# A change to a kernel

A Trainium2 kernel in raw Bass. Each change is traced through the code before it is run; then its result is given, and at the end why.

## The inputs

From the reference program:

~~~python
kernel_name = 'mk_xattn_ffn_d4_seqx_r4_7d67ff'
~~~

The reference program's inputs, by name, type and shape:

~~~text
x: float32 [8, 256, 256]
ctx_1024: float32 [8, 256, 256]
mask_BxS2_bk0: bool [8, 256]
L0_xattn_rms_scale: float32 [256]
L0_xattn_q_w: float32 [4, 256, 64]
L0_xattn_kv_w: float32 [2, 1, 256, 64]
L0_xattn_out_w: float32 [4, 64, 256]
L0_ffn_Wg: float32 [256, 8]
L0_ffn_W1: float32 [8, 256, 512]
L0_ffn_b1: float32 [8, 512]
L0_ffn_W2: float32 [8, 512, 256]
L0_ffn_b2: float32 [8, 256]
L1_xattn_Wq: float32 [256, 256]
L1_xattn_bq: float32 [256]
L1_xattn_Wk: float32 [256, 256]
L1_xattn_bk: float32 [256]
L1_xattn_Wv: float32 [256, 256]
L1_xattn_bv: float32 [256]
L1_xattn_Wo: float32 [256, 256]
L1_xattn_bo: float32 [256]
L1_ffn_gate_W: float32 [256, 8]
L1_ffn_gate_b: float32 [8]
L1_ffn_W1: float32 [8, 256, 512]
L1_ffn_b1: float32 [8, 512]
L1_ffn_W2: float32 [8, 512, 256]
L1_ffn_b2: float32 [8, 256]
L1_ffn_ln_gamma: float32 [256]
L1_ffn_ln_beta: float32 [256]
L2_xattn_ig_kernel: float32 [768, 4]
L2_xattn_ig_bias: float32 [4]
L2_xattn_fg_kernel: float32 [768, 4]
L2_xattn_fg_bias: float32 [4]
L2_xattn_outnorm_weight: float32 [4, 64]
L2_ffn_W_r: float32 [256, 256]
L2_ffn_W_k: float32 [256, 256]
L2_ffn_W_v: float32 [256, 256]
L2_ffn_mu_r: float32 [256]
L2_ffn_mu_k: float32 [256]
L3_xattn_Wq: float32 [256, 256]
L3_xattn_bq: float32 [256]
L3_xattn_Wk: float32 [256, 256]
L3_xattn_bk: float32 [256]
L3_xattn_Wv: float32 [256, 256]
L3_xattn_bv: float32 [256]
L3_xattn_Wo: float32 [256, 256]
L3_xattn_bo: float32 [256]
L3_ffn_router_w: float32 [8, 256]
L3_ffn_router_b: float32 [8]
L3_ffn_W: float32 [8, 256, 512]
L3_ffn_V: float32 [8, 256, 512]
L3_ffn_W_out: float32 [8, 512, 256]
~~~

## The kernel

This version passes the check below. Parts that the changes do not touch are left out, as marked.

~~~python
from contextlib import ExitStack
import numpy as np
import concourse.bass as bass
from concourse import mybir
F32 = mybir.dt.float32
BF16 = mybir.dt.bfloat16
I32 = mybir.dt.int32
U32 = mybir.dt.uint32
U8 = mybir.dt.uint8
ALU = mybir.AluOpType
ACT = mybir.ActivationFunctionType
AX = mybir.AxisListType
P = 128
B, S, D = 8, 256, 256
TPB = S // P
NT = B * TPB
# ... lines 17 to 22 left out
CAPACITY = 512
# ... lines 24 to 45 left out
class Chain:
    def __init__(self, eng, sem, base=0):
        self.eng, self.sem, self.base, self.n = eng, sem, base, 0
# ... lines 49 to 54 left out
def layer_norm_stats(vector, X, stats, moments, var_eps, stats_done, ready, eps=LN_EPS):
    for t in range(NT):
        vector.bn_stats(stats[:, t, :], X[:, t, :]).then_inc(stats_done, 1)
    for t in range(NT):
        vector.wait_ge(stats_done, t + 1)
        vector.bn_aggr(moments[:, t, :], stats[:, t, :]).then_inc(stats_done, 1)
    vector.wait_ge(stats_done, 2 * NT)
    vector.tensor_scalar(var_eps[:, :], moments[:, :, 1], eps, None, ALU.add).then_inc(ready, 1)
def layer_norm_root(pool, G, rstd, var_eps, var_ready, rstd_ready):
    pool.wait_ge(var_ready, 1)
    pool.tensor_tensor(rstd[:, :], var_eps[:, :], G.mhalf(NT), ALU.pow).then_inc(rstd_ready, 1)
def over_batches(eng, front, pair, pairs, finish):
    def body(b, q, before, after):
        for g in range(pairs):
# ... lines 69 to 71 left out
            if after is not None and g in front:
                front[g](after, 1 - q)
# ... lines 74 to 82 left out
    for piece in finish.values():
        piece(B - 1, 1)
# ... lines 85 to 91 stand in the diff
    BEHIND = 3
    LAST = PAIRS * B
    X, PS, name = G.X, G.PS, layer + "_"
    w, vec, w_landed = G.weights["w_" + layer], G.weights["v_" + layer], G.landed[layer]
    with ExitStack() as ctx:
# ... lines 97 to 100 left out
        ctxT = sb("ctxT", [P, 2, DC, S])
        stats, moments, var_eps, rstd = G.stats, G.moments, G.var_eps, sb("rstd", [P, NT])
        xn, xnT = sb("xn", [P, TPB, D]), sb("xnT", [P, DC, S])
# ... lines 104 to 114 left out
        xn_ready, xT_done, xnT_ready = sem("xn_ready"), sem("xT_done"), sem("xnT_ready")
        k_done, k_ready, q_done, q_ready = sem("k_done"), sem("k_ready"), sem("q_done"), sem("q_ready")
        v_done, v_ready = sem("v_done"), sem("v_ready")
# ... lines 118 to 122 left out
        encT_done, encT_ready, out_done = sem("encT_done"), sem("encT_ready"), sem("out_done")
        bo_added, added = sem("bo_added"), sem("added")
        bq, bk = vec[:, 0:2 * DC], vec[:, 2 * DC:4 * DC]
        bv, bo = vec[:, 4 * DC:4 * DC + D], vec[:, 4 * DC + D:4 * DC + 2 * D]
        ps_x, ps_q, ps_o, ps_m = PS[0], PS[1], PS[6], PS[7]
        ps_s, ps_t = [PS[2], PS[3]], [PS[4], PS[5]]
        block = ctx.enter_context(nc.Block())
        def place(i):
            return i // 8, i // 4 % 2, 32 * (i % 4)
        @block.sync
        def _(sync):
            for b in range(B):
                after(sync, v_done, b - 1)
                sync.dma_start(ctxT[:, b % 2, :, :], ctx_t[b].rearrange("(c p) n -> p c n", p=P)).then_inc(ctx_landed[b % 2], 16)
        @block.gpsimd
        def _(pool):
# ... lines 139 to 154 stand in the diff
            act.mul(nbq[:, :], bq, -0.25)
            act.mul(q_scale[:, 0:1], G.const("even16"), -0.25)
            act.mul(q_scale[:, 1:2], G.const("odd16"), -0.25).then_inc(nbq_ready, 1)
            act.wait_ge(nbq_ready, 1)
            def keys(b):
                act.wait_ge(k_done, b + 1)
                after(act, t_done, HEADS * (b - 1))
# ... lines 162 to 165 left out
                ins.then_inc(k_ready, 1)
            def x_turned(b):
                act.wait_ge(xT_done, b + 1)
                after(act, q_done, b)
                act.copy(xnT[:, :, :].rearrange("p c s -> p (c s)"), ps_x[:, :]).then_inc(xnT_ready, 1)
# ... lines 171 to 188 left out
            def enc_turned(b):
                act.wait_ge(encT_done, b + 1)
                after(act, out_done, b)
                act.copy(encT[:, :, :].rearrange("p c s -> p (c s)"), ps_x[:, :]).then_inc(encT_ready, 1)
# ... lines 193 to 195 left out
            for u in range(LAST + PAIRS):
# ... lines 197 to 203 left out
                    x_turned(b + 1)
                if s == 1 and b + 1 < B:
# ... lines 206 to 211 stand in the diff
        def _(vector):
            if G.moments_made:
                vector.sem_inc(var_ready, 1)
            else:
                layer_norm_stats(vector, X, stats, moments, var_eps, stats_done, var_ready)
# ... lines 217 to 219 left out
            vector.wait_ge(w_landed, 16 * 2)
            vector.wait_ge(zeros_ready, 1)
            vector.wait_ge(ones_ready, 1)
            def values(b):
                vector.wait_ge(v_done, b + 1)
                after(vector, pv_done, 4 * (b - 1))
# ... lines 226 to 229 left out
                ins.then_inc(v_ready, 1)
# ... lines 231 to 238 left out
            def top(g):
# ... lines 240 to 242 left out
                after(vector, t_done, HEADS * (b - 1))
                vector.wait_ge(q_ready, b + 1)
                vector.tensor_tensor(q_top[:, b % 2, p, c, :], ps_m[:, 0:S], q[:, b % 2, p, c, :], ALU.add).then_inc(top_ready, 1)
            def encode(b, i):
# ... lines 247 to 249 left out
                after(vector, encT_done, b)
# ... lines 251 to 253 left out
            def add(b):
                vector.wait_ge(out_done, b + 1)
# ... lines 256 to 270 stand in the diff
                    if b:
                        encode(b - 1, 0)
# ... lines 273 to 276 left out
        def _(pe):
            ident = G.const("ident")
            pe.wait_ge(w_landed, 16 * 2)
            def turn(source, to):
                for c in range(DC):
                    for i in range(TPB):
                        ins = pe.transpose(to[:, c * S + i * P:c * S + (i + 1) * P],
                                           source[:, i, c * P:(c + 1) * P], ident)
                return ins
# ... lines 286 to 291 left out
            def project_k(b):
                pe.wait_ge(ctx_landed[b % 2], 16 * (b // 2 + 1))
                after(pe, q_ready, b + 1 if b else 0)
                project(1, ctxT[:, b % 2, :, :]).then_inc(k_done, 1)
            def turn_x(b):
                pe.wait_ge(xn_ready, b + 1)
                after(pe, encT_ready, b - 2)
                turn(xn, ps_x).then_inc(xT_done, 1)
            def project_q(b):
                pe.wait_ge(xnT_ready, b + 1)
                if b:
                    after(pe, added, b - 2)
                    after(pe, v_ready, b if b > 1 else 0)
                else:
                    pe.wait_ge(k_ready, 1)
                project(0, xnT).then_inc(q_done, 1)
            def project_v(b):
# ... lines 309 to 314 stand in the diff
                                        start=c == 0, stop=c == DC - 1)
                ins.then_inc(v_done, 1)
            def scores(u):
                t = u - BEHIND
                now, then = u < LAST, 0 <= t < LAST
                if now:
                    if u % PAIRS == 0:
                        pe.wait_ge(q_ready, u // PAIRS + 1)
                        pe.wait_ge(k_ready, u // PAIRS + 1)
                    after(pe, max_ready, 2 * u)
                if then:
                    pe.wait_ge(top_ready, t // 2 + 1)
                    after(pe, prob_ready, 2 * t)
# ... lines 328 to 354 left out
            def values(g):
                b, i = divmod(g, 4)
                pe.wait_ge(prob_ready, 4 * g + 4)
                if i == 0:
                    pe.wait_ge(v_ready, b + 1)
                after(pe, oT_ready, g)
# ... lines 361 to 365 left out
            def turn_outputs(b, i):
                pe.wait_ge(oT_ready, 4 * b + 4)
                if i == 0:
# ... lines 369 to 374 stand in the diff
            def turn_enc(b):
                pe.wait_ge(enc_ready, TPB * (b + 1))
                turn(enc, ps_x).then_inc(encT_done, 1)
# ... lines 378 to 388 stand in the diff
            project_q(0)
            for u in range(LAST + PAIRS):
# ... lines 391 to 397 left out
                    turn_x(b + 1)
                if s == 1 and b + 1 < B:
# ... lines 400 to 411 stand in the diff
def moments_step(vector, X, stats, moments, step, made, stats_done):
    if 0 <= step - 2 < NT:
        t = step - 2
        vector.wait_ge(made, t + 1)
        vector.bn_stats(stats[:, t, :], X[:, t, :]).then_inc(stats_done, 1)
    if 0 <= step - 3 < NT:
        t = step - 3
        vector.wait_ge(stats_done, max(2 * t, 1))
        vector.bn_aggr(moments[:, t, :], stats[:, t, :]).then_inc(stats_done, 1)
CAP_TILES = B * S // R + 1
REGION = CAP_TILES * R
SPARE = E * REGION
TOKENS = B * S
# ... lines 425 to 438 stand in the diff
        self.logits, self.best = sb("logits", [P, 2, TPB, E]), sb("best", [P, NT, 8])
        self.best_at = sb("best_at", [P, NT, 8], U32)
# ... lines 441 to 452 left out
        self.moments_ready, self.rstd_ready, self.xn_ready = sem("moments_ready"), sem("rstd_ready"), sem("xn_ready")
        self.xT_done, self.xT_ready, self.logits_done = sem("xT_done"), sem("xT_ready"), sem("logits_done")
        self.chosen_ready, self.counted, self.placed = sem("chosen_ready"), sem("counted"), sem("placed")
# ... lines 456 to 461 stand in the diff
        vector.wait_ge(self.chain_s, self.ran)
    def begin(self, vector):
        for k in range(self.W):
            vector.tensor_copy(self.running[:, k, :], self.G.const("region"))
        self.chain(vector, vector.memset(self.src[:, :, D:ROW], 0.0))
        self.chain(vector, vector.tensor_copy(self.src[:, :, TOK], self.G.const("token")))
    def moments_of(self, vector, b):
        for t in (TPB * b, TPB * b + 1):
            ins = vector.bn_stats(self.stats[:, t, :], self.G.X[:, t, :])
        self.chain(vector, ins)
        for t in (TPB * b, TPB * b + 1):
            ins = vector.bn_aggr(self.moments[:, t, :], self.stats[:, t, :])
        self.chain(vector, ins)
        pair = slice(TPB * b, TPB * (b + 1))
        vector.tensor_scalar(self.var_eps[:, pair], self.moments[:, pair, 1], LN_EPS, None,
                             ALU.add).then_inc(self.moments_ready, 1)
    def root(self, pool, b):
        pair = slice(TPB * b, TPB * (b + 1))
        pool.wait_ge(self.moments_ready, b + 1)
        pool.tensor_tensor(self.rstd[:, pair], self.var_eps[:, pair], self.G.mhalf(TPB), ALU.pow).then_inc(self.rstd_ready, 1)
    def normalize(self, eng, b):
        eng.wait_ge(self.rstd_ready, b + 1)
        for t in (TPB * b, TPB * b + 1):
            ins = eng.tensor_scalar(self.src[:, t, 0:D], self.G.X[:, t, :], self.moments[:, t, 0:1],
                                       self.rstd[:, t:t + 1], ALU.subtract, ALU.mult)
        ins.then_inc(self.xn_ready, 1)
    def turn(self, pe, b):
        to = self.turned_in[b % len(self.turned_in)]
        pe.wait_ge(self.xn_ready, b + 1)
        after(pe, self.xT_ready, b + 1 - len(self.turned_in))
        for c in range(DC):
            for k in range(TPB):
                ins = pe.transpose(to[:, c * S + k * P:c * S + (k + 1) * P],
                                   self.src[:, TPB * b + k, c * P:(c + 1) * P], self.G.const("ident"))
        ins.then_inc(self.xT_done, 1)
    def turned(self, act, b):
        act.wait_ge(self.xT_done, b + 1)
        after(act, self.logits_done, b - 1)
        act.copy(self.xT[:, b % 2, :, :].rearrange("p c s -> p (c s)"),
                 self.turned_in[b % len(self.turned_in)][:, :]).then_inc(self.xT_ready, 1)
# ... lines 502 to 506 left out
    def route(self, pe, b):
        to = self.small(b, "logits")
        pe.wait_ge(self.xT_ready, b + 1)
        after(pe, self.chosen_ready, b + 1 - len(self.logits_in))
        for k in range(TPB):
            for c in range(DC):
                ins = pe.matmul(to[:, k * E:(k + 1) * E], self.xT[:, b % 2, c, k * P:(k + 1) * P], self.w[:, c, :],
                                start=c == 0, stop=c == DC - 1)
        ins.then_inc(self.logits_done, 1)
    def choose(self, vector, b):
        pair, q = slice(TPB * b, TPB * (b + 1)), b % 2
        vector.wait_ge(self.logits_done, b + 1)
        after(vector, self.counted, b - 1)
        vector.tensor_tensor(self.logits[:, q, :, :], self.small(b, "logits").rearrange("p (t e) -> p t e", e=E),
                             self.bias[:, :].unsqueeze(1).to_broadcast([P, TPB, E]), ALU.add).then_inc(self.logits_read, 1)
        vector.wait_ge(self.logits_read, b + 1)
        for k in range(TPB):
            ins = vector.max(self.best[:, TPB * b + k, :], self.logits[:, q, k, :])
        self.chain(vector, ins)
        for k in range(TPB):
            ins = vector.max_index(self.best_at[:, TPB * b + k, :], self.best[:, TPB * b + k, :], self.logits[:, q, k, :])
        self.chain(vector, ins)
        self.chain(vector, vector.tensor_copy(self.expert[:, pair, :], self.best_at[:, pair, 0:2]))
        self.chain(vector, vector.tensor_tensor(self.chosen[:, q, :, 0:2, :],
                                                self.G.const("iota").unsqueeze(1).unsqueeze(1).to_broadcast([P, TPB, 2, E]),
                                                self.expert[:, pair, :].unsqueeze(3).to_broadcast([P, TPB, 2, E]), ALU.is_equal))
        vector.tensor_tensor(self.chosen[:, q, :, 2, :], self.chosen[:, q, :, 0, :], self.chosen[:, q, :, 1, :],
                             ALU.add).then_inc(self.chosen_ready, 1)
    def count(self, pe, b):
        which = slice(2, 3) if self.joint else slice(0, 2)
        of = lambda t: self.chosen[:, b % 2, t, which, :].rearrange("p k e -> p (k e)")
        n = self.W * E
        rank, total = self.small(b, "rank"), self.small(b, "total")
        before, ones = self.G.const("before"), self.G.const("ones")
        pe.wait_ge(self.chosen_ready, b + 1)
        after(pe, self.placed, b)
        pe.matmul(rank[:, 0:n], before, of(0), start=True, stop=True)
        pe.matmul(rank[:, n:2 * n], before, of(1), start=True, stop=False)
        pe.matmul(rank[:, n:2 * n], ones, of(0), start=False, stop=True)
        pe.matmul(total, ones, of(0), start=True, stop=False)
        pe.matmul(total, ones, of(1), start=False, stop=True).then_inc(self.counted, 1)
    def place(self, vector, b):
        pair, q = slice(TPB * b, TPB * (b + 1)), b % 2
        flat = lambda t: t.rearrange("p w e -> p (w e)")
        vector.wait_ge(self.counted, b + 1)
        self.chain(vector, vector.tensor_tensor(self.rank[:, :, :, :].rearrange("p t w e -> p t (w e)"),
                                                self.small(b, "rank").rearrange("p (t n) -> p t n", t=TPB),
                                                flat(self.running[:, :, :]).unsqueeze(1).to_broadcast([P, TPB, self.W * E]),
                                                ALU.add))
        vector.tensor_tensor(flat(self.running[:, :, :]), flat(self.running[:, :, :]), self.small(b, "total"),
                             ALU.add).then_inc(self.counts_read, 1)
        rank = self.rank[:, :, :, :]
        if self.joint:
            rank = rank.to_broadcast([P, TPB, 2, E])
        self.chain(vector, vector.tensor_tensor(self.picked[:, :, :, :], self.chosen[:, q, :, 0:2, :], rank, ALU.mult))
        self.chain(vector, vector.tensor_reduce(self.slot[:, pair, :], self.picked[:, :, :, :], AX.X, ALU.add))
        from_ = self.expert[:, pair, 0:1] if self.joint else self.slot[:, pair, 1:2]
        vector.tensor_copy(self.src[:, pair, TO:TO + 1], from_)
        vector.tensor_copy(self.slots[:, pair, :], self.slot[:, pair, :]).then_inc(self.placed, 1)
    def scatter(self, pool, b):
        pool.wait_ge(self.placed, b + 1)
        for t in (TPB * b, TPB * b + 1):
            for k in range(2 if self.joint else 1):
                pool.indirect_dma_start(self.G.rows[0][:, :], bass.IndirectOffsetOnAxis(self.slots[:, t, k:k + 1], 0),
                                        self.src[:, t, :], None).then_inc(self.scattered, 16)
# ... lines 572 to 574 left out
    def bound(self, vector):
        chain = lambda ins: self.chain(vector, ins)
        region = self.G.const("region").unsqueeze(1).to_broadcast([P, self.W, E])
        tiles, first = self.tiles[:, :, :], self.first[:, :, :]
        vector.wait_ge(self.counts_read, B)
        vector.tensor_copy(self.bounds[:, :, 2, :], self.running[:, :, :]).then_inc(self.ends_ready, 1)
        chain(vector.tensor_tensor(tiles, self.running[:, :, :], region, ALU.subtract))
        if self.capacity:
            chain(vector.tensor_scalar(tiles, tiles, float(self.capacity), None, ALU.min))
        chain(vector.tensor_scalar(tiles, tiles, float(R - 1), 1.0 / R, ALU.add, ALU.mult))
        chain(vector.tensor_scalar(self.tiles_i[:, :, :], tiles, -0.498, None, ALU.add))
        chain(vector.tensor_scalar(tiles, self.tiles_i[:, :, :], 1.0, None, ALU.max))
        for k in range(self.W):
            ins = vector.tensor_tensor_scan(self.first[:, k, :], self.G.const("ones")[:, 0:E], self.tiles[:, k, :], 0.0,
                                            ALU.mult, ALU.add)
        chain(ins)
        vector.tensor_copy(self.bounds[:, :, 0, :], first)
        chain(vector.tensor_tensor(first, first, tiles, ALU.subtract))
        chain(vector.scalar_tensor_tensor(out=tiles, in0=region, scalar=1.0 / R, in1=first, op0=ALU.mult, op1=ALU.subtract))
        vector.tensor_copy(self.bounds[:, :, 1, :], tiles).then_inc(self.bounds_ready, 1)
# ... lines 595 to 598 left out
class Pass:
    def __init__(self, sem, p):
        s = lambda n: sem(f"{n}{p}_")
        self.x_landed, self.xT_done, self.xT_ready = s("x_landed"), s("xT_done"), s("xT_ready")
        self.h_done, self.hT_ready = s("h_done"), [s("hT0_ready"), s("hT1_ready")]
        self.gate_ready, self.gated = s("gate_ready"), s("gated")
        self.y_done, self.y_ready, self.stored = s("y_done"), s("y_ready"), s("stored")
# ... lines 606 to 612 stand in the diff
    HALVES = ((0, 1), (2, 3))
    X, PS = G.X, G.PS
# ... lines 615 to 621 stand in the diff
        xt, xT = sb("xt", [P, ROW]), sb("xT", [P, DC, R])
        hT, gate = sb("hT", [P, HC, R]), sb("gate", [P, HC, R])
# ... lines 624 to 632 left out
        weights_landed = [sem(f"weights{q}_landed") for q in range(WB)]
# ... lines 634 to 636 left out
        added, stats_done = [sem("first_added"), sem("both_added")], sem("stats_done")
# ... lines 638 to 640 left out
        passes = [Pass(sem, p) for p in range(2 if BOOST else 1)]
# ... lines 642 to 652 left out
        def gain(pool, b):
# ... lines 654 to 656 left out
            pool.tensor_tensor(took[:, pair, 0, :], took[:, pair, 0, :],
                               gamma_beta[:, 0, :].unsqueeze(1).to_broadcast([P, TPB, D]), ALU.mult).then_inc(x_moved, 1)
            pool.wait_ge(x_moved, b + 1)
            pool.tensor_tensor(x, x, took[:, pair, 0, :], ALU.add)
        def combine(vector):
            for step in range(NT + 3):
                for behind, k in ((0, 0), (1, 1)):
# ... lines 664 to 668 left out
                    else:
                        vector.wait_ge(added[0], t + 1)
# ... lines 671 to 714 left out
        def _(sync):
            if biases is not None:
                sync.dma_start(b1[:, :, :].rearrange("p e c -> p (e c)"), biases[0]).then_inc(biases_landed, 16)
                sync.dma_start(b2[:, :, :].rearrange("p e d -> p (e d)"), biases[1]).then_inc(biases_landed, 16)
            if BOOST:
                sync.dma_start(gamma_beta[:, :, :].rearrange("p i d -> p (i d)"), affine).then_inc(affine_landed, 16)
            sync.wait_ge(rt.ends_ready, 1)
            rt.pad(sync, 0, pads[0], range(0, E, 2))
            sync.wait_ge(rt.bounds_ready, 1)
            ends = [ends_of(sync, p) for p in range(len(passes))]
            sync.wait_ge(rt.scattered, rt.all_scattered)
            for p, at in enumerate(passes):
                prime(sync, at.x_landed)
                if p:
                    sync.wait_ge(passes[0].sent, 16 + 16 * count)
                    sync.sem_inc(went_on, 1)
                def tiles(e, lo, hi):
                    sync.wait_ge(rt.padded[p][e], 16)
# ... lines 733 to 736 left out
                count = each_expert(ends[p], tiles)
                sync.wait_ge(at.x_free, PRIMED + count)
                sync.dma_start(xt[:, :], G.rows[p][0:R, :]).then_inc(at.x_landed, 16)
                sync.wait_ge(at.stored, 16 + 16 * count)
# ... lines 741 to 743 left out
            if out_rows is not None:
                for b in range(B):
                    pair = slice(TPB * b, TPB * (b + 1))
                    sync.wait_ge(added[1], TPB * (b + 1))
                    sync.dma_start(out_rows[:, pair, :], X[:, pair, :]).then_inc(out_stored, 16)
                sync.wait_ge(out_stored, 16 * B)
            sync.wait_ge(passes[-1].x_landed, PRIMED + 16 * count + 16)
            sync.sem_inc(went_on, 1)
        @block.gpsimd
        def _(pool):
            for p, at in enumerate(passes):
# ... lines 755 to 765 stand in the diff
            pool.wait_ge(rt.bounds_ready, 1)
            ends = [ends_of(pool, p) for p in range(len(passes))]
            for p, at in enumerate(passes):
                def tiles(e, lo, hi):
                    with pool.Fori(lo, hi) as j:
# ... lines 771 to 774 left out
                        if BOOST and p == 0:
# ... lines 776 to 790 left out
        def _(act):
            def load(n):
                q, e = n % WB, n % E
                for i in reversed(range(UP)):
                    act.dma_start(up[q][i][:, :, :], weights[i][e].rearrange("(c p) n -> p c n", p=P)).then_inc(weights_landed[q], 16)
# ... lines 796 to 802 stand in the diff
            act.wait_ge(shifted, 1)
            act.activation(weight[:, :, :], weight[:, :, :], ACT.Exp).then_inc(weight_ready, 1)
            if not GLU:
                act.wait_ge(biases_landed, 32)
            act.wait_ge(rt.bounds_ready, 1)
            ends = [ends_of(act, p) for p in range(len(passes))]
            for p, at in enumerate(passes):
# ... lines 810 to 812 left out
                if p:
                    act.wait_ge(passes[0].sent, 16 + 16 * count)
                    act.sem_inc(went_on, 1)
                def expert(e, lo, hi):
                    n = E * p + e
                    if n + WB - 1 < E * len(passes):
                        if e:
                            act.wait_ge(at.y_done, PRIMED + lo)
                        elif p:
                            act.wait_ge(passes[0].y_done, PRIMED + count)
# ... lines 823 to 825 left out
                    with act.Fori(lo, hi) as j:
# ... lines 827 to 836 left out
                        if BOOST and p == 0:
                            act.wait_ge(at.boosted, PRIMED + j)
                            act.dma_start(meta[:, :], rows(j)[:, 0:D]).then_inc(at.meta_landed, 16)
# ... lines 840 to 859 stand in the diff
            if capacity:
                shares(vector.scalar_tensor_tensor(out=kept[:, :, :], in0=rt.expert[:, :, :], scalar=-float(REGION),
                                                   in1=rt.slot[:, :, :], op0=ALU.mult, op1=ALU.add))
                shares(vector.tensor_scalar(kept[:, :, :], kept[:, :, :], float(capacity), None, ALU.is_lt))
            vector.wait_ge(weight_ready, 1)
            shares(vector.tensor_reduce(total[:, :], weight[:, :, :] if over_all else weight[:, :, 0:2], AX.X, ALU.add))
# ... lines 866 to 869 left out
            if capacity:
# ... lines 871 to 876 left out
            for p, at in enumerate(passes):
# ... lines 878 to 880 left out
                def xT_of(j):
                    vector.wait_ge(at.xT_done, PRIMED + j + 1)
                    vector.wait_ge(at.h_done, PRIMED + 2 * j)
                    vector.tensor_copy(xT[:, :, :].rearrange("p c r -> p (c r)"), ps_t[:, 0:D]).then_inc(at.xT_ready, 1)
                    vector.tensor_copy(marks[:, bass.ds(j, 1), :].rearrange("p o k -> p (o k)"), xt[:, TOK:TOK + 2]).then_inc(at.x_free, 1)
                xT_of(0)
                def expert(e, lo, hi):
                    with vector.Fori(lo, hi) as j:
# ... lines 889 to 922 left out
                        if BOOST and p == 0:
# ... lines 924 to 928 left out
            if BOOST:
                fuse(vector)
            else:
                combine(vector)
# ... lines 933 to 939 stand in the diff
                    rt.turn(pe, step - 1)
                if 3 <= step <= B + 2:
                    rt.count(pe, step - 3)
            pe.wait_ge(rt.bounds_ready, 1)
            ends = [ends_of(pe, p) for p in range(len(passes))]
            for p, at in enumerate(passes):
                prime(pe, at.xT_done, at.h_done, at.y_done)
                def transposes(j):
                    pe.wait_ge(at.x_landed, PRIMED + 16 * j + 16)
                    pe.wait_ge(at.xT_ready, PRIMED + j)
                    for c in range(DC):
                        ins = pe.transpose(ps_t[:, c * R:(c + 1) * R], xt[:, c * P:(c + 1) * P], G.const("ident"))
                    ins.then_inc(at.xT_done, 1)
                transposes(0)
                def expert(e, lo, hi):
# ... lines 955 to 957 left out
                    with pe.Fori(lo, hi) as j:
                        pe.wait_ge(at.xT_ready, PRIMED + j + 1)
# ... lines 960 to 972 left out
                                ins = pe.matmul(ps_y[:, 0:D], hT[:, m, :], down[q][:, m, :], start=m == 0, stop=m == HC - 1)
# ... lines 974 to 985 stand in the diff
    HEADS, DH = 4, 64
# ... lines 987 to 990 left out
    X, PS, name = G.X, G.PS, "a0_"
    with ExitStack() as ctx:
        sb = lambda n, shape, dt=F32: ctx.enter_context(nc.sbuf_tensor(name + n, shape, dt))
        sem = semaphores(nc, ctx, name)
        w, wk, wv, gain = (G.weights[n] for n in ("w_att0", "wk_att0", "wv_att0", "gain_att0"))
        context = G.context
        kept, floor = sb("kept", [P, B, S]), sb("floor", [P, B, S])
        stats, moments = sb("stats", [P, NT, 6]), sb("moments", [P, NT, 2])
        c_stats, c_moments = sb("c_stats", [P, NT, 6]), sb("c_moments", [P, NT, 2])
        var_eps, c_sq = sb("var_eps", [P, NT]), sb("c_sq", [P, NT])
        rstd, xf, cf = sb("rstd", [P, NT]), sb("xf", [P, NT]), sb("cf", [P, NT])
        xn, cn = sb("xn", [P, TPB, D]), sb("cn", [P, TPB, D])
        xnT, cnT = sb("xnT", [P, DC, S]), sb("cnT", [P, DC, S])
        turn = sb("turn", [P, 2, DC, S])
# ... lines 1005 to 1015 left out
        xn_ready, xT_done, xnT_ready = sem("xn_ready"), sem("xT_done"), sem("xnT_ready")
        q_turn, k_turn, recip_s, masked_ready = sem("q_turn"), sem("k_turn"), sem("reciprocals"), sem("masked_ready")
        q_done, q_ready, k_done, k_ready = sem("q_done"), sem("q_ready"), sem("k_done"), sem("k_ready")
        v_done, v_ready = sem("v_done"), sem("v_ready")
        score_done, max_ready, prob_ready = sem("score_done"), sem("max_ready"), sem("prob_ready")
        probT_done, probT_ready, pv_done = sem("probT_done"), sem("probT_ready"), sem("pv_done")
        enc_ready, encT_done, encT_ready = sem("enc_ready"), sem("encT_done"), sem("encT_ready")
        out_done, added = sem("out_done"), sem("added")
# ... lines 1024 to 1027 left out
        def _(pool):
            step = Chain(pool, root_s)
# ... lines 1030 to 1067 left out
        def _(vector):
# ... lines 1069 to 1091 left out
            def normalize(b, q):
                vector.wait_ge(xT_done, PRIMED + b)
                for k in range(TPB):
                    t = TPB * b + k
                    vector.tensor_scalar(xn[:, k, :], X[:, t, :], moments[:, t, 0:1], xf[:, bass.ds(t, 1)],
                                         ALU.subtract, ALU.mult)
                    ins = vector.tensor_scalar(cn[:, k, :], context[:, t, :], cf[:, bass.ds(t, 1)], None, ALU.mult)
                ins.then_inc(xn_ready, 1)
# ... lines 1100 to 1256 left out
def l2_attention(nc, G, a):
    HEADS, DH = 4, 64
# ... lines 1259 to 1262 left out
    X, PS, name = G.X, G.PS, "a2_"
    BIG = 3.0e38
    with ExitStack() as ctx:
# ... lines 1266 to 1268 left out
        ctxT = sb("ctxT", [P, B, DC, S])
        stats, moments = sb("stats", [P, NT, 6]), sb("moments", [P, NT, 2])
        var_eps, rstd = sb("var_eps", [P, NT]), sb("rstd", [P, NT])
        xn, xnT = sb("xn", [P, TPB, D]), sb("xnT", [P, B, DC, S])
# ... lines 1273 to 1283 left out
        mean, root = sb("mean", [P, TPB * HEADS]), sb("root", [P, TPB * HEADS])
        ctx_landed, zeros_ready, vaug_s = sem("ctx_landed"), sem("zeros_ready"), sem("vaug_ready")
        stats_done, var_ready, rstd_ready = sem("stats_done"), sem("var_ready"), sem("rstd_ready")
        gates_summed, xn_ready, xT_done, xnT_ready = sem("gates_summed"), sem("xn_ready"), sem("xT_done"), sem("xnT_ready")
# ... lines 1288 to 1293 left out
        scaled_ready, gained, added = sem("scaled_ready"), sem("gained"), sem("added")
# ... lines 1295 to 1369 left out
        def _(vector):
# ... lines 1371 to 1375 left out
            def normalize(b):
                vector.wait_ge(xT_done, PRIMED + b)
                for k in range(TPB):
                    ins = vector.tensor_scalar(xn[:, k, :], X[:, TPB * b + k, :], moments[:, TPB * b + k, 0:1],
                                               rstd[:, bass.ds(TPB * b + k, 1)], ALU.subtract, ALU.mult)
                ins.then_inc(xn_ready, 1)
# ... lines 1382 to 1554 left out
def l2_ffn(nc, G, a):
    X, PS, name = G.X, G.PS, "f2_"
    with ExitStack() as ctx:
# ... lines 1558 to 1560 left out
        stats, moments = sb("stats", [P, NT, 6]), sb("moments", [P, NT, 2])
        var_eps, rstd = sb("var_eps", [P, NT]), sb("rstd", [P, NT])
        xn = sb("xn", [P, 2, TPB, D])
# ... lines 1564 to 1571 left out
        step_s, out_s, added = sem("steps"), sem("out"), sem("added")
        xn_ready, xT_done, xnT_ready = sem("xn_ready"), sem("xT_done"), sem("xnT_ready")
# ... lines 1574 to 1645 left out
        def _(pe):
# ... lines 1647 to 1649 left out
            def turn(b, q):
                pe.wait_ge(xn_ready, PRIMED + b + 1)
                pe.wait_ge(xnT_ready, PRIMED + b)
                for c in range(DC):
                    for k in range(TPB):
                        ins = pe.transpose(PS[q][:, c * S + k * P:c * S + (k + 1) * P],
                                           xn[:, q, k, c * P:(c + 1) * P], ident)
                ins.then_inc(xT_done, 1)
# ... lines 1658 to 1684 left out
class Shared:
    def __init__(self, X, consts, PS):
        self.X, self.consts, self.PS = X, consts, PS
# ... lines 1688 to 1699 left out
def build(nc, a, out):
    x_rows = a["x"].rearrange("b (k p) d -> p (b k) d", p=P)
    out_rows = out.rearrange("b (k p) d -> p (b k) d", p=P)
    with ExitStack() as ctx:
        X = ctx.enter_context(nc.sbuf_tensor("X", [P, NT, D], F32))
        consts = ctx.enter_context(nc.sbuf_tensor("consts", [P, CONSTS], F32))
        PS = [ctx.enter_context(nc.psum_tensor(f"bank{i}", [P, 512], F32)) for i in range(8)]
        x_landed = ctx.enter_context(nc.semaphore("x_landed"))
        stored = ctx.enter_context(nc.semaphore("stored"))
        G = Shared(X, consts, PS)
        G.moments_made = False
        G.stats = ctx.enter_context(nc.sbuf_tensor("x_stats", [P, NT, 6], F32))
        G.moments = ctx.enter_context(nc.sbuf_tensor("x_moments", [P, NT, 2], F32))
        G.var_eps = ctx.enter_context(nc.sbuf_tensor("x_var_eps", [P, NT], F32))
        G.mask = ctx.enter_context(nc.sbuf_tensor("mask", [P, B, S], U8))
        G.mask_landed = ctx.enter_context(nc.semaphore("mask_landed"))
        G.context = ctx.enter_context(nc.sbuf_tensor("context", [P, NT, D], F32))
        G.context_landed = ctx.enter_context(nc.semaphore("context_landed"))
        G.weights, G.landed = {}, {}
        for layer, parts in KEPT.items():
            G.landed[layer] = ctx.enter_context(nc.semaphore(f"weights_{layer}_landed"))
            for n, shape in parts:
                G.weights[n] = ctx.enter_context(nc.sbuf_tensor("kept_" + n, [P] + shape, F32))
        G.out_rows, G.out_written = out_rows, False
        G.rows = [nc.dram_tensor(f"rows{i}", (SPARE + R, ROW), F32, kind="Internal").ap() for i in range(2)]
        G.yout = nc.dram_tensor("yout", (2 * TOKENS + 2 * R, D), F32, kind="Internal").ap()
        G.pads = [ctx.enter_context(nc.sbuf_tensor(f"pad{i}", [P, ROW], F32)) for i in range(2)]
        zeroed = ctx.enter_context(nc.semaphore("zeroed"))
        with nc.Block() as block:
# ... lines 1729 to 1738 left out
            def keep(eng, layer):
                for n, shape in KEPT[layer]:
# ... lines 1741 to 1747 left out
                    eng.dma_start(to, source).then_inc(G.landed[layer], 16)
            @block.scalar
            def _(act):
                act.dma_start(G.context[:, :, :], a["ctx"].rearrange("b (k p) d -> p (b k) d", p=P)).then_inc(G.context_landed, 16)
                act.dma_start(G.mask[:, :, :].rearrange("p b s -> p (b s)"), a["kept"].to_broadcast([P, B * S])).then_inc(G.mask_landed, 16)
# ... lines 1753 to 1759 left out
        for layer in LAYERS:
            layer(nc, G, a)
        with nc.Block() as block:
            @block.sync
            def _(sync):
                if not G.out_written:
                    sync.dma_start(out_rows, X[:, :, :]).then_inc(stored, 16)
# ... lines 1767 to 1769 left out
                for layer, parts in KEPT.items():
                    sync.wait_ge(G.landed[layer], 16 * len(parts))
# ... lines 1772 to 1783 stand in the diff
    def put(name, value):
        lo, hi = CONST[name]
# ... lines 1786 to 1869 left out
~~~

## The check

Each version is built for the chip and then run in the instruction-level simulator with its race detector on. The run must end, and the outputs must be finite and agree with the reference within bounds. A version can fail by a data race, a semaphore race, a deadlock, NaN or inf, wrong values, a read of memory that it has not written, or a refusal by the build. The simulator fills memory that was never written with NaN and refuses most reads of bytes that still belong to an earlier tile.

## Change 1, to the kernel above

~~~diff
--- before.py
+++ after.py
@@ -85,7 +85,7 @@
 def after(eng, sem, count):
     if count > 0:
         eng.wait_ge(sem, count)
-def mha_block(nc, G, layer, ctx_t):
+def mha_block(nc, G, layer, ctx_t, rt):
     HEADS, DH = 16, D // 16
     VW, SLOTS = 32, 8
     PAIRS = HEADS // 2
@@ -139,16 +139,22 @@
             layer_norm_root(pool, G, rstd, var_eps, var_ready, rstd_ready)
             pool.wait_ge(rstd_ready, 1)
             pool.wait_ge(w_landed, 16 * 2)
-            for b in range(B):
-                after(pool, xT_done, b)
-                for i in range(TPB):
-                    t = TPB * b + i
-                    ins = pool.tensor_scalar(xn[:, i, :], X[:, t, :], moments[:, t, 0:1], rstd[:, t:t + 1],
-                                             ALU.subtract, ALU.mult)
-                ins.then_inc(xn_ready, 1)
-                pool.wait_ge(xn_ready, b + 1)
-                x = X[:, TPB * b:TPB * (b + 1), :]
-                pool.tensor_tensor(x, x, bo.unsqueeze(1).to_broadcast([P, TPB, D]), ALU.add).then_inc(bo_added, 1)
+            for b in range(B + 3):
+                if b < B:
+                    after(pool, xT_done, b)
+                    for i in range(TPB):
+                        t = TPB * b + i
+                        ins = pool.tensor_scalar(xn[:, i, :], X[:, t, :], moments[:, t, 0:1], rstd[:, t:t + 1],
+                                                 ALU.subtract, ALU.mult)
+                    ins.then_inc(xn_ready, 1)
+                    pool.wait_ge(xn_ready, b + 1)
+                    x = X[:, TPB * b:TPB * (b + 1), :]
+                    pool.tensor_tensor(x, x, bo.unsqueeze(1).to_broadcast([P, TPB, D]), ALU.add).then_inc(bo_added, 1)
+                if b >= 4:
+                    rt.root(pool, b - 4)
+                    rt.normalize(pool, b - 4)
+                if b >= 5:
+                    rt.scatter(pool, b - 5)
         @block.scalar
         def _(act):
             act.wait_ge(w_landed, 16 * 2)
@@ -206,6 +212,8 @@
                     queries(b + 1)
                 if s == 2 and b + 1 < B:
                     keys(b + 1)
+                if s == 4 and b >= 2:
+                    rt.turned(act, b - 2)
                 if s == 6 and b:
                     enc_turned(b - 1)
         @block.vector
@@ -256,15 +264,23 @@
                 vector.wait_ge(bo_added, b + 1)
                 x = X[:, TPB * b:TPB * (b + 1), :]
                 vector.tensor_tensor(x, ps_q[:, :].rearrange("p (k d) -> p k d", d=D), x, ALU.add).then_inc(added, 1)
+            rt.begin(vector)
             values(0)
             for u in range(LAST + PAIRS):
                 b, s = divmod(u, PAIRS)
+                if s == 0 and b >= 2:
+                    vector.wait_ge(added, b - 1)
+                    rt.moments_of(vector, b - 2)
                 if u < LAST:
                     maximum(2 * u)
                 if u % 2 == 0 and 0 <= (u - 2) // 2 < 4 * B:
                     top((u - 2) // 2)
                 if u < LAST:
                     maximum(2 * u + 1)
+                if s == 3 and b >= 3:
+                    rt.place(vector, b - 3)
+                if s == 6 and b >= 2:
+                    rt.choose(vector, b - 2)
                 if s == 5:
                     if b + 1 < B:
                         values(b + 1)
@@ -309,6 +325,7 @@
                 to = ps_q if b else ps_o
                 if b:
                     pe.wait_ge(k_ready, b + 1)
+                after(pe, rt.counts_read, b - 3)
                 for i in range(TPB):
                     for c in range(DC):
                         ins = pe.matmul(to[:, i * D:(i + 1) * D], ctxT[:, b % 2, c, i * P:(i + 1) * P], w[:, 2, c, :],
@@ -369,6 +386,7 @@
                     pe.wait_ge(top_ready, min(4 * b + 6, 4 * B))
                 else:
                     pe.wait_ge(xnT_ready, min(b + 3, B))
+                    after(pe, rt.xT_ready, b)
                 for g in range(4):
                     ins = pe.transpose((ps_m, ps_x)[i][:, g * P:(g + 1) * P], oT[:, g, i * P:(i + 1) * P], ident)
                 ins.then_inc(oT_done, 1)
@@ -378,11 +396,25 @@
             def project_out(b):
                 pe.wait_ge(encT_ready, b + 1)
                 pe.wait_ge(v_ready, min(b + 3, B))
+                after(pe, rt.logits_read, b)
                 for i in range(TPB):
                     for c in range(DC):
                         ins = pe.matmul(ps_q[:, i * D:(i + 1) * D], encT[:, c, i * P:(i + 1) * P], w[:, 3, c, :],
                                         start=c == 0, stop=c == DC - 1)
                 ins.then_inc(out_done, 1)
+            def count_chosen(b):
+                pe.wait_ge(k_ready, min(b + 5, B))
+                after(pe, added, b + 2)
+                rt.count(pe, b)
+            def turn_routed(b):
+                pe.wait_ge(xnT_ready, min(b + 4, B))
+                after(pe, encT_ready, b + 1)
+                rt.turn(pe, b)
+            def route(b):
+                pe.wait_ge(v_ready, min(b + 4, B))
+                after(pe, added, b + 1)
+                rt.route(pe, b)
+            pe.wait_ge(rt.w_landed, 32)
             project_k(0)
             project_v(0)
             turn_x(0)
@@ -400,12 +432,18 @@
                     project_q(b + 1)
                 if s == 2 and b + 1 < B:
                     project_k(b + 1)
+                if s == 3 and b >= 2:
+                    if b >= 3:
+                        count_chosen(b - 3)
+                    turn_routed(b - 2)
                 if s == 4 and b + 1 < B:
                     project_v(b + 1)
                 if s == 5 and b:
                     turn_outputs(b - 1, 0)
                     turn_outputs(b - 1, 1)
                 if s == 6 and b:
+                    if b >= 2:
+                        route(b - 2)
                     turn_enc(b - 1)
                 if s == 7 and b:
                     project_out(b - 1)
@@ -425,14 +463,14 @@
 ROW = D + 16
 TOK, TO = D, D + 1
 class Dispatch:
-    def __init__(self, nc, G, ctx, name, layer, joint, capacity, turned_in, logits_in, counts_in):
+    def __init__(self, nc, G, ctx, name, layer, joint, capacity=None):
         sb = lambda n, shape, dt=F32: ctx.enter_context(nc.sbuf_tensor(name + n, shape, dt))
         sem = semaphores(nc, ctx, name)
         self.G, self.joint, self.capacity = G, joint, capacity
         self.W = 1 if joint else 2
         self.w, self.bias = G.weights["w_" + layer], G.weights["b_" + layer]
         self.w_landed = G.landed[layer]
-        self.turned_in, self.logits_in, self.counts_in = turned_in, logits_in, counts_in
+        self.routed = 0
         self.stats, self.moments = sb("stats", [P, NT, 6]), sb("moments", [P, NT, 2])
         self.var_eps, self.rstd = sb("var_eps", [P, NT]), sb("rstd", [P, NT])
         self.xT = sb("xT", [P, 2, DC, S])
@@ -456,6 +494,8 @@
         self.logits_read, self.counts_read = sem("logits_read"), sem("counts_read")
         self.scattered, self.ends_ready, self.bounds_ready = sem("scattered"), sem("ends_ready"), sem("bounds_ready")
         self.padded = [[sem(f"padded{n}{e}_") for e in range(E)] for n in range(self.W)]
+    def in_banks(self, turned_in, logits_in, counts_in):
+        self.turned_in, self.logits_in, self.counts_in = turned_in, logits_in, counts_in
     def chain(self, vector, ins):
         self.ran += 1
         ins.then_inc(self.chain_s, 1)
@@ -606,7 +646,7 @@
         self.meta_landed = s("meta_landed")
         self.boosted, self.sent = s("boosted"), s("sent")
         self.x_free, self.marks_ready = s("x_free"), s("marks_ready")
-def moe_block(nc, G, name, layer, weights, biases, capacity=None, over_all=True, affine=None, out_rows=None):
+def moe_block(nc, G, name, rt, weights, biases, capacity=None, over_all=True, affine=None, out_rows=None):
     GLU, BOOST = biases is None, affine is not None
     UP = len(weights) - 1
     WB = 3
@@ -615,7 +655,8 @@
     with ExitStack() as ctx:
         sb = lambda m, shape, dt=F32: ctx.enter_context(nc.sbuf_tensor(name + m, shape, dt))
         sem = semaphores(nc, ctx, name)
-        rt = Dispatch(nc, G, ctx, name + "r_", layer, not BOOST, capacity, [PS[0], PS[1]], [PS[2], PS[3]], PS[4])
+        routed = rt.routed
+        rt.in_banks([PS[0], PS[1]], [PS[2], PS[3]], PS[4])
         up = [[sb(f"up{q}{i}", [P, DC, H]) for i in range(UP)] for q in range(WB)]
         down = [sb(f"down{q}", [P, HC, D]) for q in range(WB)]
         b1, b2 = sb("b1", [P, E, HC]), sb("b2", [P, E, D])
@@ -755,11 +796,16 @@
                 pool.dma_start(G.yout[2 * TOKENS + p * R:2 * TOKENS + (p + 1) * R, :], pads[0][:, 0:D]).then_inc(at.stored, 16)
                 if BOOST and p == 0:
                     pool.dma_start(G.rows[1][SPARE:SPARE + R, :], pads[0][:, :]).then_inc(at.sent, 16)
-            for step in range(B + 3):
-                if step < B:
-                    rt.root(pool, step)
-                if step >= 3:
-                    rt.scatter(pool, step - 3)
+            if routed:
+                rt.root(pool, B - 1)
+                rt.scatter(pool, B - 2)
+                rt.scatter(pool, B - 1)
+            else:
+                for step in range(B + 3):
+                    if step < B:
+                        rt.root(pool, step)
+                    if step >= 3:
+                        rt.scatter(pool, step - 3)
             if BOOST:
                 pool.wait_ge(rt.ends_ready, 1)
                 rt.pad(pool, 1, pads[1], range(E))
@@ -796,7 +842,7 @@
                 act.dma_start(down[q][:, :, :], weights[UP][e].rearrange("(c p) n -> p c n", p=P)).then_inc(weights_landed[q], 16)
             for n in range(WB - 1):
                 load(n)
-            for b in range(B):
+            for b in range(routed, B):
                 rt.turned(act, b)
             act.wait_ge(rt.ends_ready, 1)
             rt.pad(act, 0, pads[0], range(1, E, 2))
@@ -840,20 +886,27 @@
                 count = each_expert(ends[p], expert)
         @block.vector
         def _(vector):
-            rt.begin(vector)
+            if routed:
+                rt.moments_of(vector, B - 1)
+                rt.place(vector, B - 2)
+                rt.normalize(vector, B - 1)
+                rt.choose(vector, B - 1)
+                rt.place(vector, B - 1)
+            else:
+                rt.begin(vector)
+                for step in range(B + 3):
+                    if step < B:
+                        rt.moments_of(vector, step)
+                    if 1 <= step <= B:
+                        rt.normalize(vector, step - 1)
+                    if 2 <= step <= B + 1:
+                        rt.choose(vector, step - 2)
+                    if step >= 3:
+                        rt.place(vector, step - 3)
+            rt.bound(vector)
             if BOOST:
                 vector.memset(row2[:, D:ROW], 0.0).then_inc(row2_ready, 1)
                 vector.wait_ge(row2_ready, 1)
-            for step in range(B + 3):
-                if step < B:
-                    rt.moments_of(vector, step)
-                if 1 <= step <= B:
-                    rt.normalize(vector, step - 1)
-                if 2 <= step <= B + 1:
-                    rt.choose(vector, step - 2)
-                if step >= 3:
-                    rt.place(vector, step - 3)
-            rt.bound(vector)
             shares = Chain(vector, share_s)
             vector.tensor_tensor(weight[:, :, :], rt.best[:, :, :], rt.best[:, :, 0:1].to_broadcast([P, NT, 8]),
                                  ALU.subtract).then_inc(shifted, 1)
@@ -933,7 +986,12 @@
         @block.tensor
         def _(pe):
             pe.wait_ge(rt.w_landed, 32)
-            for step in range(1, B + 4):
+            if routed:
+                rt.count(pe, B - 2)
+                rt.turn(pe, B - 1)
+                rt.route(pe, B - 1)
+                rt.count(pe, B - 1)
+            for step in () if routed else range(1, B + 4):
                 if 2 <= step <= B + 1:
                     rt.route(pe, step - 2)
                 if step <= B:
@@ -974,12 +1032,24 @@
                         ins.then_inc(at.y_done, 1)
                 each_expert(ends[p], expert)
 def l0_ffn(nc, G, a):
-    moe_block(nc, G, "f0_", "route0", (a["W1_0"], a["W2_0"]), (a["b1_0"], a["b2_0"]))
-def l1_ffn(nc, G, a):
-    moe_block(nc, G, "f1_", "route1", (a["W1_1"], a["W2_1"]), (a["b1_1"], a["b2_1"]), affine=a["affine1"])
-def l3_ffn(nc, G, a):
-    moe_block(nc, G, "f3_", "route3", (a["W_3"], a["V_3"], a["Wout_3"]), None, capacity=CAPACITY, over_all=False,
-              out_rows=G.out_rows)
+    with ExitStack() as ctx:
+        rt = Dispatch(nc, G, ctx, "r0_", "route0", True)
+        moe_block(nc, G, "f0_", rt, (a["W1_0"], a["W2_0"]), (a["b1_0"], a["b2_0"]))
+def attend_and_route(nc, G, a, layer, rt):
+    rt.in_banks([G.PS[0]], [G.PS[1]], G.PS[1])
+    mha_block(nc, G, layer, a["ctxT"], rt)
+    rt.routed = B - 1
+def l1(nc, G, a):
+    with ExitStack() as ctx:
+        rt = Dispatch(nc, G, ctx, "r1_", "route1", False)
+        attend_and_route(nc, G, a, "mha1", rt)
+        moe_block(nc, G, "f1_", rt, (a["W1_1"], a["W2_1"]), (a["b1_1"], a["b2_1"]), affine=a["affine1"])
+def l3(nc, G, a):
+    with ExitStack() as ctx:
+        rt = Dispatch(nc, G, ctx, "r3_", "route3", True, CAPACITY)
+        attend_and_route(nc, G, a, "mha3", rt)
+        moe_block(nc, G, "f3_", rt, (a["W_3"], a["V_3"], a["Wout_3"]), None, capacity=CAPACITY, over_all=False,
+                  out_rows=G.out_rows)
 MASK_FILL = 2.3819763e38
 NO_FLOOR = -3.4e38
 def l0_attention(nc, G, a):
@@ -1772,12 +1842,10 @@
 LAYERS = (
     l0_attention,
     l0_ffn,
-    lambda nc, G, a: mha_block(nc, G, "mha1", a["ctxT"]),
-    l1_ffn,
+    l1,
     l2_attention,
     l2_ffn,
-    lambda nc, G, a: mha_block(nc, G, "mha3", a["ctxT"]),
-    l3_ffn,
+    l3,
 )
 def constants():
     c = np.zeros((P, CONSTS), np.float32)
~~~

### Trace

1. Hunks in order.
   - `mha_block` takes `rt`.
   - Pool's loop grows to `range(B + 3)` with `rt.root`, `rt.normalize`, `rt.scatter`.
   - Act adds `rt.turned(act, b - 2)` at s=4.
   - Vector adds `rt.begin`, `moments_of` (s=0), `place` (s=3), `choose` (s=6).
   - PE's `project_v` waits `counts_read`; `turn_outputs` waits `rt.xT_ready`; `project_out` waits `logits_read`. New `count_chosen`, `turn_routed` (s=3) and `route` (s=6) come with a `w_landed` wait.
   - `Dispatch` loses its bank arguments and gains `routed` and `in_banks`. `moe_block` takes `rt` and runs only the tail when `routed`.
   - `l1` and `l3` hold one `rt` over both blocks, with banks `[PS[0]]`, `[PS[1]]`, `PS[1]` in attention.

2. Do the batches add up? The attention loop has b=0..8. `moments_of`, turn, `choose` and `route` cover 0..6; `place` and count cover 0..5 (b-3). Pool's b=4..10 gives normalize 0..6, and 5..10 gives scatter 0..5. The later block does moments, root, normalize, turn, route and choose for 7, and count, place and scatter for 6 and 7. `range(routed, B)` with routed=7 gives turned(7). Each batch occurs once and the cumulative semaphore values continue.

3. Does Pool stall the loop? At its b=4 it waits `xT_done` 4, from turn_x(3) in attention loop 2. It then normalizes batch 4, and root(0) waits `moments_ready` 1, issued by Vector at loop 2, s=0 after `added` 1. turn_routed(0) at loop 2, s=3 has its `xn_ready`. At b=5 `scatter(0)` waits `placed` 1 from loop 3, s=3, and xn(6) is needed only in loop 5. The printed lines show no cycle. The exact slot of `add` is left out.

4. Who writes the operands first? `rt.begin` fills `running`, the tail of `src` and TOK before the loop. `rt.moments` is Dispatch's own tensor. Pool reads it after `moments_ready`, which follows `self.chain` waits, and reads `rstd` after `rstd_ready`. Pool's compute operands are all SBUF. The router weight and bias are covered by `pe.wait_ge(rt.w_landed, 32)`, and Vector reads the bias after `logits_done`, which follows it.

5. PS[0] in loop b: turn_x(b+1), turn_routed(b-2), turn_outputs(b-1, 1), turn_enc(b-1).
   - `turn_routed` waits `xnT_ready` min(b+2, 8) and `encT_ready` b-1, covering both earlier readers.
   - `turn_outputs` for b-1 waits `rt.xT_ready` b-1, which is turned(b-2).
   - In loop 8 the values are 8, 7 and 7.
   The bank is ordered, including the last trip.

6. PS[1], middle trip b=5: project_q(6), project_k(6), count(2), project_v(6), route(3), project_out(4).
   - count(2) waits `k_ready` min(7, 8)=7 and `added` 4.
   - project_v(6) waits `counts_read` 3, so place(2) has read rank and total.
   - route(3) waits `v_ready` 7 and `added` 4; project_out(4) waits `logits_read` 4.
   - Next loop, project_q(7) waits `added` 5.
   This trip closes.

7. Do the trips without `project_v` keep count-to-route ordered? Loop 7 has count(4) at u=59 and route(5) at u=62. The `counts_read` wait for 5 has gone with `project_v(8)`. However `scores(61)` waits `max_ready` 122, which needs Vector's maxima of u=60, issued after place(4) at u=59. Place's own counted and chain waits gate that progress. Scores supplies the ordering here.

8. Loop 8: count(5) at u=67 writes rank and total in PS[1]; Vector's place(5) at u=67 waits `counted` 6 and reads them. At u=70 PE issues route(6), which writes logits into PS[1]. Its waits are `v_ready` min(10, 8)=8, `added` 7, `rt.xT_ready` 7 and `chosen_ready` 6.
   - `v_ready` 8 comes from loop 6, `added` 7 from loop 7, and `chosen_ready` 6 from choose(5) in loop 7.
   - `xT_ready` 7 follows Act, which follows turn(6), which follows Pool's normalize(6). That needs `moments_ready` 7, set at u=64, before place(5). Pool's preceding scatter(4) needs only `placed` 5, that is place(4); scatter(5) comes after normalize(6).
   None implies `counts_read` 6.

9. Does another PE wait close it? For u >= 67, `now` is false and t=u-3 is at least 64, so `scores` waits for nothing. turn_outputs(7, 0) waits `top_ready` 32, from top(31) at u=64, before place(5). `oT_ready` 32 has its producer in left-out lines; the Vector loop as printed shows no such work between place(5) and s=5. `enc_ready` is waited only in turn_enc(7), after route(6) in the same s=6. project_out(7) waits `logits_read` 7, which follows place(5), but comes too late for route(6). Nothing printed orders place(5)'s PSUM reads before route(6)'s write.

10. Are separate columns enough? The layout in `small` is left out. Even with disjoint columns, the Trainium skill's PSUM page has a TensorE write and a VectorE read of one bank and quadrant collide whatever the columns, and asks for semaphore guarding by bank. In time, route(6) lies behind transposes and an Act copy, so actual overlap is unlikely; the missing edge is what a detector could report.

11. The routed block: count(6) uses PS[4], turn(7) PS[1], route(7) PS[3]. Vector's place(6) waits `counted` 7, which PE's count(6) provides from `chosen_ready` 7 and `placed` 6. choose(7) waits `counted` 6 and writes half 1, while count(6) reads half 0. No cycle appears.

12. Space: `rt` now lives beside the attention buffers. `src` alone is 16 × 272 × 4 = 17408 bytes per partition, and the full total cannot be formed because allocations are left out.

13. Weighing: the steady state is guarded closely, and deadlock and uninitialised reads close. The open fault is route(6) writing PS[1] in the drain trip with no edge from place(5)'s reads. It is an ordering gap rather than a certain collision, so a pass remains possible if only true overlap or overlapping bytes are reported. The forecast is a data race on the PSUM bank.

Verdict before the run: it fails with a data race (chance of passing: 45 in 100).

### Result

The version failed with a data race.

~~~text
PsumBankConflict: PSUM bank conflict (core 0): PE WRITE(bank1) and the earlier DVE READ(bank1) both use PSUM bank 1, partitions 0-31, and nothing orders them: the earlier instruction is DVE instruction #1118 and engine PE is only synchronized with DVE instructions through #1116.
Prior Instruction I-5435 : DVE TensorTensor wait:S[r1_chain]>=56 out=[dt.float32@r1_running_set:[[16, 128], [1, 16]]] in=[dt.float32@r1_running_set:[[16, 128], [1, 16]], dt.float32@bank1_set+64:[[512, 128], [1, 16]]] op=AluOpType.add  update:S[r1_counts_read]++1
Current Instruction I-7185 :  PE Matmult wait:S[r1_chosen_ready]>=6 out=[dt.float32@bank1_set:[[512, 128], [1, 8]]] in=[dt.float32@kept_w_route1_set:[[16, 128], [1, 8]], dt.float32@r1_xT_set:[[1024, 128], [1, 128]]] start_tensor_calc=True stop_tensor_calc=False tile_size=(128, 128) tile_position=(0, 0) 
~~~

## Trying a fix

Steps 8 and 9 found this: I-5435 is `place(5)` adding `total` from bank1, its `r1_chain` wait of 56 counting the rank add; I-7185 is `route(6)` with `r1_chosen_ready` 6. PE is synchronized through #1116, not #1118. `route(b)` needs `counts_read` b.

~~~diff
--- before.py
+++ after.py
@@ -413,4 +413,5 @@
             def route(b):
                 pe.wait_ge(v_ready, min(b + 4, B))
+                after(pe, rt.counts_read, b)
                 after(pe, added, b + 1)
                 rt.route(pe, b)
~~~

`counts_read` b follows both bank reads of `place(b - 1)`, so the wait covers `route(6)` and every earlier trip, loop 7 included. Its producer runs at s=3 from a count already issued by PE, and nothing printed there needs PE's s=6 work, so no deadlock is expected. Later increments come from Vector in order. The main risk is a fault hidden behind this one, in the routed tail of `moe_block`, in layer 3, or in left-out lines. Chance of passing: 77 in 100.

The patched version passed the check.

The run confirms that `counts_read` b before `route(b)` orders both reads of `place(b - 1)` ahead of the logits write, and that no fault hid behind it in the routed tail or in layer 3; the patched version was not run on a chip. The patch cures the fault and keeps the whole change. It gives up only PE's freedom to start `route(6)` before `place(5)` has read; through loop 6 `project_v` already waited for the same count.

## Why change 1 failed

The deciding rule stands in the message and on the PSUM page of the Trainium skill: different engines' accesses to one bank and quadrant must be ordered, whatever the columns. A chip raises an error and can return wrong data if the two overlap; how often they would is not run.

Before the change the logits used PS[2] and PS[3] and the counts PS[4], so these two accesses never met in one bank; in the attention block both now share PS[1].

The trace in hindsight. The forecast was right. Steps 8 and 9 decided it, and they hold. Step 9 rested partly on left-out lines for the producer of `oT_ready`; the message settles that no wait there closed the gap. Step 10 left the columns open: the message shows those of the reported pair disjoint, 0 to 7 against 64 to 79, and the checker objecting by bank. Step 10's "actual overlap is unlikely" remains a guess, not run. Step 7's ordering of loop 7 drew no report ahead of the loop 8 pair, and the patched version makes it explicit with `counts_read` 5 at `route(5)`.

To carry over. When a change puts several producers into one PSUM bank of a software pipeline, walk the drain trips: where a guard is carried by an instruction that stops early, here `project_v`, the remaining writer needs a wait of its own, unless another wait already gives the order, as `scores` does in loop 7.
